# Rework of the scan's closing schedule (last two routing blocks and last tile) and of when the first two experts' weights are loaded

A Trainium2 kernel in raw Bass, reviewed for correctness before it was run.

## The reference

~~~python
import numpy as np
import jax
import jax.numpy as jnp
def _softmax(x, axis=-1):
    return jax.nn.softmax(x, axis=axis)
def _gelu(x):
    return jax.nn.gelu(x, approximate=True)
def _silu(x):
    return jax.nn.silu(x)
def _sigmoid(x):
    return jax.nn.sigmoid(x)
def _layernorm(x, axis=-1, eps=1e-05):
    m = jnp.mean(x, axis=axis, keepdims=True)
    v = jnp.var(x, axis=axis, keepdims=True)
    return (x - m) / jnp.sqrt(v + eps)
def _scatter_add(tgt, idx, src, axis=0):
    return tgt.at[idx].add(src)
def _segment_sum(src, seg, n):
    return jax.ops.segment_sum(src, seg, n)
kernel_name = 'mk_seq_preln_d2_jaxref_r8_e4fa82'
def setup_inputs(seed: int=0):
    np.random.seed(seed)
    _w = jnp.asarray
    def _L0_attn_setup():
        import jax, jax.numpy as jnp
        import numpy as np
        DIM = 256
        STATE = 64
        DT_RANK = 128
        CHUNK = 64
        key = jax.random.key(seed)
        ks = jax.random.split(key, 8)
        B, L, D, N, R = (4, 256, DIM, STATE, DT_RANK)
        x = jax.random.normal(ks[0], (B, L, D), dtype=jnp.float32)
        norm_w = jnp.ones((D,), jnp.float32)
        norm_b = jnp.zeros((D,), jnp.float32)
        x_proj_w = jax.random.normal(ks[1], (R + 2 * N, D), jnp.float32) * (1.0 / np.sqrt(D))
        dt_proj_w = jax.random.normal(ks[2], (D, R), jnp.float32) * (1.0 / np.sqrt(R))
        dt_proj_b = jax.random.normal(ks[3], (D,), jnp.float32) * 0.01
        A_log = jnp.log(jnp.tile(jnp.arange(1, N + 1, dtype=jnp.float32)[None, :], (D, 1)))
        D_param = jnp.ones((D,), jnp.float32)
        out_proj_w = jax.random.normal(ks[4], (D, D), jnp.float32) * (1.0 / np.sqrt(D))
        return {'x': x, 'norm_w': norm_w, 'norm_b': norm_b, 'x_proj_w': x_proj_w, 'dt_proj_w': dt_proj_w, 'dt_proj_b': dt_proj_b, 'A_log': A_log, 'D_param': D_param, 'out_proj_w': out_proj_w}
    _L0_attn_in = _L0_attn_setup()
    def _L0_ffn_setup():
        import jax, jax.numpy as jnp
        import numpy as np
        import math
        D_MODEL = 256
        D_FF = 1024
        NUM_EXPERTS = 8
        TOP_K = 2
        CAPACITY_FACTOR = 1.25
        BATCH, SEQ = (4, 256)
        def _moe_forward(x, Wg, w1, w2):
            B, T, d = x.shape
            S = B * T
            E, K = (NUM_EXPERTS, TOP_K)
            C = math.ceil(CAPACITY_FACTOR * S * K / E)
            xr = x.reshape(S, d)
            probs = jax.nn.softmax(xr @ Wg, axis=-1)
            gate_vals, expert_idx = jax.lax.top_k(probs, K)
            flat_e = expert_idx.reshape(-1)
            oh = jax.nn.one_hot(flat_e, E, dtype=jnp.int32)
            pos = jnp.sum((jnp.cumsum(oh, axis=0) - 1) * oh, axis=1)
            kept = pos < C
            i = jnp.arange(S * K)
            slot = i % K * S + i // K
            sentinel = S * K
            pos_w = jnp.where(kept, pos, C)
            dispatch_mask = jnp.full((E, C), sentinel, dtype=jnp.int32)
            dispatch_mask = dispatch_mask.at[flat_e, pos_w].set(slot.astype(jnp.int32), mode='drop')
            combine_weights = (gate_vals * kept.reshape(S, K)).T
            dispatched = xr[dispatch_mask.reshape(-1) % S].reshape(E, C, d)
            h = jax.nn.relu(jnp.einsum('ecd,edf->ecf', dispatched, w1))
            expert_out = jnp.einsum('ecf,efd->ecd', h, w2)
            rerouted = jnp.zeros((S * K + 1, d), dtype=expert_out.dtype)
            rerouted = rerouted.at[dispatch_mask.reshape(-1)].set(expert_out.reshape(-1, d))
            rerouted = rerouted[:-1].reshape(K, S, d)
            out = jnp.einsum('ks,ksm->sm', combine_weights, rerouted)
            return out.reshape(B, T, d)
        key = jax.random.key(seed)
        k1, k2, k3, k4 = jax.random.split(key, 4)
        x = jax.random.normal(k1, (BATCH, SEQ, D_MODEL), dtype=jnp.float32)
        Wg = jax.random.normal(k2, (D_MODEL, NUM_EXPERTS), dtype=jnp.float32) * 0.02
        w1 = jax.random.normal(k3, (NUM_EXPERTS, D_MODEL, D_FF), dtype=jnp.float32) * 0.02
        w2 = jax.random.normal(k4, (NUM_EXPERTS, D_FF, D_MODEL), dtype=jnp.float32) * 0.02
        return {'x': x, 'Wg': Wg, 'w1': w1, 'w2': w2}
    _L0_ffn_in = _L0_ffn_setup()
    def _L1_attn_setup():
        import jax, jax.numpy as jnp
        import numpy as np
        D_MODEL = 256
        N_HEADS = 16
        D_K = D_MODEL // N_HEADS
        EPS = 1e-06
        key = jax.random.key(seed)
        ks = jax.random.split(key, 9)
        s = 1.0 / np.sqrt(D_MODEL)
        return {'x': jax.random.normal(ks[0], (4, 512, D_MODEL), dtype=jnp.float32), 'Wq': jax.random.normal(ks[1], (D_MODEL, D_MODEL), dtype=jnp.float32) * s, 'bq': jnp.zeros((D_MODEL,), dtype=jnp.float32), 'Wk': jax.random.normal(ks[2], (D_MODEL, D_MODEL), dtype=jnp.float32) * s, 'bk': jnp.zeros((D_MODEL,), dtype=jnp.float32), 'Wv': jax.random.normal(ks[3], (D_MODEL, D_MODEL), dtype=jnp.float32) * s, 'bv': jnp.zeros((D_MODEL,), dtype=jnp.float32), 'Wo': jax.random.normal(ks[4], (D_MODEL, D_MODEL), dtype=jnp.float32) * s, 'bo': jnp.zeros((D_MODEL,), dtype=jnp.float32)}
    _L1_attn_in = _L1_attn_setup()
    def _L1_ffn_setup():
        import jax, jax.numpy as jnp
        import numpy as np
        DIM_IN = 256
        DIM_HIDDEN = 1024
        key = jax.random.key(seed)
        k_x, k_g, k_u, k_d = jax.random.split(key, 4)
        s_in = 1.0 / np.sqrt(DIM_IN)
        s_hid = 1.0 / np.sqrt(DIM_HIDDEN)
        x = jax.random.normal(k_x, (4, 256, DIM_IN), dtype=jnp.float32)
        w_gate = jax.random.uniform(k_g, (DIM_HIDDEN, DIM_IN), jnp.float32, -s_in, s_in)
        w_up = jax.random.uniform(k_u, (DIM_HIDDEN, DIM_IN), jnp.float32, -s_in, s_in)
        w_down = jax.random.uniform(k_d, (DIM_IN, DIM_HIDDEN), jnp.float32, -s_hid, s_hid)
        return {'x': x, 'w_gate': w_gate, 'w_up': w_up, 'w_down': w_down}
    _L1_ffn_in = _L1_ffn_setup()
    _d = {'L0_attn_x': _L0_attn_in['x'], 'L0_attn_norm_w': _L0_attn_in['norm_w'], 'L0_attn_norm_b': _L0_attn_in['norm_b'], 'L0_attn_x_proj_w': _L0_attn_in['x_proj_w'], 'L0_attn_dt_proj_w': _L0_attn_in['dt_proj_w'], 'L0_attn_dt_proj_b': _L0_attn_in['dt_proj_b'], 'L0_attn_A_log': _L0_attn_in['A_log'], 'L0_attn_D_param': _L0_attn_in['D_param'], 'L0_attn_out_proj_w': _L0_attn_in['out_proj_w'], 'L0_ffn_Wg': _L0_ffn_in['Wg'], 'L0_ffn_w1': _L0_ffn_in['w1'], 'L0_ffn_w2': _L0_ffn_in['w2'], 'L1_attn_Wq': _L1_attn_in['Wq'], 'L1_attn_bq': _L1_attn_in['bq'], 'L1_attn_Wk': _L1_attn_in['Wk'], 'L1_attn_bk': _L1_attn_in['bk'], 'L1_attn_Wv': _L1_attn_in['Wv'], 'L1_attn_bv': _L1_attn_in['bv'], 'L1_attn_Wo': _L1_attn_in['Wo'], 'L1_attn_bo': _L1_attn_in['bo'], 'L1_ffn_w_gate': _L1_ffn_in['w_gate'], 'L1_ffn_w_up': _L1_ffn_in['w_up'], 'L1_ffn_w_down': _L1_ffn_in['w_down']}
    _x0 = _d['L0_attn_x']
    _d['L0_attn_x'] = jax.random.normal(jax.random.fold_in(jax.random.key(seed), 1), (2, 1024, 256), dtype=_x0.dtype)
    del _x0
    return _d
def reference(L0_attn_x, L0_attn_norm_w, L0_attn_norm_b, L0_attn_x_proj_w, L0_attn_dt_proj_w, L0_attn_dt_proj_b, L0_attn_A_log, L0_attn_D_param, L0_attn_out_proj_w, L0_ffn_Wg, L0_ffn_w1, L0_ffn_w2, L1_attn_Wq, L1_attn_bq, L1_attn_Wk, L1_attn_bk, L1_attn_Wv, L1_attn_bv, L1_attn_Wo, L1_attn_bo, L1_ffn_w_gate, L1_ffn_w_up, L1_ffn_w_down):
    def _L0_attn_ref(x, norm_w, norm_b, x_proj_w, dt_proj_w, dt_proj_b, A_log, D_param, out_proj_w):
        import jax, jax.numpy as jnp
        import numpy as np
        DIM = 256
        STATE = 64
        DT_RANK = 128
        CHUNK = 64
        B, L, D = x.shape
        N = STATE
        mu = jnp.mean(x, axis=-1, keepdims=True)
        var = jnp.var(x, axis=-1, keepdims=True)
        xn = (x - mu) / jnp.sqrt(var + 1e-05) * norm_w + norm_b
        proj = xn @ x_proj_w.T
        R = dt_proj_w.shape[1]
        delta, B_ssm, C_ssm = jnp.split(proj, [R, R + N], axis=-1)
        delta = jax.nn.softplus(delta @ dt_proj_w.T + dt_proj_b)
        A = -jnp.exp(A_log)
        c_idx = jnp.arange(L) % CHUNK
        C_used = C_ssm[:, c_idx, :]
        def step(h, inp):
            dt, b, xt, c = inp
            dA = jnp.exp(dt[:, :, None] * A)
            h = dA * h + dt[:, :, None] * b[:, None, :] * xt[:, :, None]
            y = jnp.einsum('bdn,bn->bd', h, c)
            return (h, y)
        h0 = jnp.zeros((B, D, N), x.dtype)
        xs = (jnp.moveaxis(delta, 1, 0), jnp.moveaxis(B_ssm, 1, 0), jnp.moveaxis(xn, 1, 0), jnp.moveaxis(C_used, 1, 0))
        _, ys = jax.lax.scan(step, h0, xs)
        y = jnp.moveaxis(ys, 0, 1)
        return (y + x * D_param) @ out_proj_w.T
    def _L0_ffn_ref(x, Wg, w1, w2):
        import jax, jax.numpy as jnp
        import numpy as np
        import math
        D_MODEL = 256
        D_FF = 1024
        NUM_EXPERTS = 8
        TOP_K = 2
        CAPACITY_FACTOR = 1.25
        BATCH, SEQ = (4, 256)
        def _moe_forward(x, Wg, w1, w2):
            B, T, d = x.shape
            S = B * T
            E, K = (NUM_EXPERTS, TOP_K)
            C = math.ceil(CAPACITY_FACTOR * S * K / E)
            xr = x.reshape(S, d)
            probs = jax.nn.softmax(xr @ Wg, axis=-1)
            gate_vals, expert_idx = jax.lax.top_k(probs, K)
            flat_e = expert_idx.reshape(-1)
            oh = jax.nn.one_hot(flat_e, E, dtype=jnp.int32)
            pos = jnp.sum((jnp.cumsum(oh, axis=0) - 1) * oh, axis=1)
            kept = pos < C
            i = jnp.arange(S * K)
            slot = i % K * S + i // K
            sentinel = S * K
            pos_w = jnp.where(kept, pos, C)
            dispatch_mask = jnp.full((E, C), sentinel, dtype=jnp.int32)
            dispatch_mask = dispatch_mask.at[flat_e, pos_w].set(slot.astype(jnp.int32), mode='drop')
            combine_weights = (gate_vals * kept.reshape(S, K)).T
            dispatched = xr[dispatch_mask.reshape(-1) % S].reshape(E, C, d)
            h = jax.nn.relu(jnp.einsum('ecd,edf->ecf', dispatched, w1))
            expert_out = jnp.einsum('ecf,efd->ecd', h, w2)
            rerouted = jnp.zeros((S * K + 1, d), dtype=expert_out.dtype)
            rerouted = rerouted.at[dispatch_mask.reshape(-1)].set(expert_out.reshape(-1, d))
            rerouted = rerouted[:-1].reshape(K, S, d)
            out = jnp.einsum('ks,ksm->sm', combine_weights, rerouted)
            return out.reshape(B, T, d)
        return _moe_forward(x, Wg, w1, w2)
    def _L1_attn_ref(x, Wq, bq, Wk, bk, Wv, bv, Wo, bo):
        import jax, jax.numpy as jnp
        import numpy as np
        D_MODEL = 256
        N_HEADS = 16
        D_K = D_MODEL // N_HEADS
        EPS = 1e-06
        b, n, _ = x.shape
        h, d = (N_HEADS, D_K)
        def proj(W, bias):
            y = jnp.einsum('bnm,dm->bnd', x, W) + bias
            return y.reshape(b, n, h, d).transpose(0, 2, 1, 3)
        Q = jax.nn.relu(proj(Wq, bq))
        K = jax.nn.relu(proj(Wk, bk))
        V = proj(Wv, bv)
        pos = jnp.arange(n, dtype=x.dtype)
        decay = jnp.exp(-pos / n)[None, None, :, None]
        Q = Q * decay
        K = K * decay
        KV = jnp.einsum('bhnd,bhne->bhde', K, V)
        Ksum = K.sum(axis=2)
        Z = 1.0 / (jnp.einsum('bhnd,bhd->bhn', Q, Ksum)[..., None] + EPS)
        out = jnp.einsum('bhnd,bhde->bhne', Q, KV) * Z
        out = out.transpose(0, 2, 1, 3).reshape(b, n, h * d)
        return jnp.einsum('bnm,dm->bnd', out, Wo) + bo
    def _L1_ffn_ref(x, w_gate, w_up, w_down):
        import jax, jax.numpy as jnp
        import numpy as np
        DIM_IN = 256
        DIM_HIDDEN = 1024
        gate = jnp.einsum('bsd,hd->bsh', x, w_gate)
        up = jnp.einsum('bsd,hd->bsh', x, w_up)
        gated = jax.nn.silu(gate) * up
        return jnp.einsum('bsh,dh->bsd', gated, w_down)
    x = L0_attn_x
    x = x + _L0_attn_ref(_layernorm(x, axis=-1), L0_attn_norm_w, L0_attn_norm_b, L0_attn_x_proj_w, L0_attn_dt_proj_w, L0_attn_dt_proj_b, L0_attn_A_log, L0_attn_D_param, L0_attn_out_proj_w)
    x = x + _L0_ffn_ref(_layernorm(x, axis=-1), L0_ffn_Wg, L0_ffn_w1, L0_ffn_w2)
    x = x + _L1_attn_ref(_layernorm(x, axis=-1), L1_attn_Wq, L1_attn_bq, L1_attn_Wk, L1_attn_bk, L1_attn_Wv, L1_attn_bv, L1_attn_Wo, L1_attn_bo)
    x = x + _L1_ffn_ref(_layernorm(x, axis=-1), L1_ffn_w_gate, L1_ffn_w_up, L1_ffn_w_down)
    return x
_drawn_inputs = setup_inputs
def setup_inputs(seed=0):
    import zlib
    import numpy as np
    out = dict(_drawn_inputs(seed))
    spreads = {'L0_attn_norm_w': (1.0, 0.2),
     'L0_attn_norm_b': (0.0, 0.1),
     'L0_attn_D_param': (1.0, 0.6),
     'L1_attn_bq': (0.0, 2.0),
     'L1_attn_bk': (0.0, 2.0),
     'L1_attn_bv': (0.0, 0.789),
     'L1_attn_bo': (0.0, 0.8)}
    factors = {'L0_attn_dt_proj_b': 8.0,
     'L0_ffn_Wg': 8.0,
     'L0_ffn_w1': 8.0,
     'L0_ffn_w2': 8.0,
     'L1_attn_Wq': 8.0,
     'L1_attn_Wk': 8.0,
     'L1_attn_Wv': 8.0,
     'L1_attn_Wo': 4.392,
     'L1_ffn_w_gate': 5.389,
     'L1_ffn_w_up': 5.174,
     'L1_ffn_w_down': 5.188}
    for name, (base, spread) in spreads.items():
        noise = np.random.default_rng([zlib.crc32(name.encode()), seed]).standard_normal(out[name].shape)
        drawn = base * np.exp(spread * noise) if base else spread * noise
        out[name] = jnp.asarray(drawn.astype(out[name].dtype))
    for name, factor in factors.items():
        out[name] = (out[name] * factor).astype(out[name].dtype)
    return out
~~~

## The kernel before

This version passed the check below.

Parts that the change does not touch are left out, as marked.

~~~python
from contextlib import ExitStack
from math import gcd
import numpy as np
import concourse.bass as bass
from concourse import mybir
P = 128
F32 = mybir.dt.float32
BF16 = mybir.dt.bfloat16
U32 = mybir.dt.uint32
ALU = mybir.AluOpType
ACT = mybir.ActivationFunctionType
AX = mybir.AxisListType
BATCH, SEQ, D = 2, 1024, 256
TOK = BATCH * SEQ
TILES = TOK // P
DH = D // P
RANK, STATE, CSPAN = 128, 64, 64
EXPERTS, FF = 8, 1024
CAP = -(-5 * TOK * 2 // (4 * EXPERTS))
SLOTS = EXPERTS * CAP
ST = CAP // P
FT = FF // P
HEADS, DK = 16, 16
TOKEN, TOP, GATE = D, D + 1, D + 3
DX = D + 5
EPS = 1e-5
# ... lines 27 to 39 left out
class Kit:
    def __init__(self, nc, ctx):
# ... lines 42 to 44 left out
        psum = ctx.enter_context(nc.psum_tensor("psum", [P, 8 * 512], F32))
# ... lines 46 to 50 left out
    def sem(self, name):
        if name not in self.named:
            self.named[name] = self.ctx.enter_context(self.nc.semaphore("s_" + name))
        return self.named[name]
    def sb(self, name, shape, dt=F32, ctx=None):
        return (ctx or self.ctx).enter_context(self.nc.sbuf_tensor(name, shape, dt))
    def dram(self, name, shape, dt=F32):
        return self.nc.dram_tensor(name, shape, dt).ap()
class BankTable:
    def __init__(self, k, banks, keys):
        self.of, count = {}, k.products
        for u, key in enumerate(keys):
            b = u % banks
            self.of[key] = (b, count[b])
            count[b] += 1
        self.full = [k.sem(f"full{b}") for b in range(banks)]
        self.evac = [k.sem(f"evac{b}") for b in range(banks)]
# ... lines 68 to 83 left out
T = 64
CHUNKS = TOK // T
CPB = SEQ // T
G = 16
GROUPS = P // G
ROWG = 4
RCH = P // ROWG
LAG = 2
S = 8
BLKS = T // S
DECAY_PAIRS = ((0, 0), (0, 1), (0, 2), (1, 0), (1, 1), (2, 0))
INPUT_PAIRS = ((0, 0), (0, 1), (0, 2), (1, 0), (1, 1), (2, 0))
MOVED = ((0, 3), (3, 2), (5, 1))
NP = len(INPUT_PAIRS)
PAIR_ROWS = NP * DH
ROWS = S * PAIR_ROWS
UT = 2
UNIT = UT * P
UNITS = TOK // UNIT
CPU = UNIT // T
WIDE = DH * UNIT
def build(nc, a, out):
    with ExitStack() as ctx:
        k = Kit(nc, ctx)
        sem = k.sem
        s = dict(parts_d=k.dram("parts_d", [NP, DH, P, TOK], BF16),
# ... lines 110 to 112 left out
                 ident=k.sb("ident", [P, P]), eps=k.sb("eps", [P, 1]), eps_sq=k.sb("eps_sq", [P, 1]),
                 slots=k.sb("slots", [P, 2, TILES], U32), shared=k.sb("shared", [P, P * P // 2]),
                 one=k.sb("one", [P, 1]))
        cols = k.sb("cols", [P, 5, DH])
        s |= dict(zip(("norm_w", "norm_b", "dt_b", "bq", "bv"), (cols[:, i, :] for i in range(5))))
        s["cols"] = cols
        k.pool.q.memset(s["eps"][:, :], EPS)
        k.pool.q.memset(s["eps_sq"][:, :], EPS * EPS)
        k.pool.q.memset(s["one"][:, :], 1.0).then_inc(sem("ones"), 1)
        with ExitStack() as scan_ctx:
            sb = lambda name, shape, dt=F32: k.sb(name, shape, dt, scan_ctx)
            s |= dict(cmat=sb("cmat", [P, BATCH, CSPAN]), cstat=sb("cstat", [P, CSPAN // 4, 32]),
                      rows=sb("rows", [P, 2, RCH, T], BF16), xl=sb("r_xl", [P, NR, DX]),
                      xdiag=sb("xdiag", [P, 2, BLKS, S // 2, P, 2], BF16), bstat=sb("bstat", [P, 2, BLKS, P], BF16),
                      astat=s["shared"][:, :].bitcast(BF16).rearrange("p (c m) -> p c m", m=P),
                      w_proj=sb("w_proj", [P, DH, RANK + 2 * STATE]), w_dt=sb("w_dt", [P, D]),
                      mean_neg=sb("mean_neg", [P, TILES]), rstd=sb("rstd", [P, 2, TILES]))
# ... lines 130 to 148 left out
LOADS = ((("dt", 0), ("dt", 1), ("dt", 2), ("dt", 3), ("b", 0), ("b", 1)), (("x", 0), ("x", 1)), (("x", 2), ("x", 3)))
# ... lines 150 to 168 left out
ROWS_LD, TOKENS_LD = 16 * ROWG, 16 * (S // 2 + DH)
B_ST, DT_ST, X_ST = 16 * 3, 16 * 5, 16 * 5
# ... lines 171 to 196 left out
FIRST_T, REST_T = slice(0, T), slice(T, UNIT)
FIRST_P, REST_P = slice(0, T // 2), slice(T // 2, P)
# ... lines 199 to 204 left out
CLEARED = {what: n + 1 for n, what in enumerate(("a_parts", "x_parts", "bstat", "rows", *(f"astat{g}" for g in range(ROWG)),
# ... lines 206 to 434 left out
            ins.then_inc(sem("p_b"), 1)
            pe.wait_ge(sem("p_delta_out"), 1)
            for dh in range(DH):
                ins = pe.q.matmul(dt_half(dh), w_dt[:, dh * P:(dh + 1) * P], s["delta"], start=True, stop=True)
            ins.then_inc(sem("u_pt"), 1)
            project_c(pe, s, bank_c[:, 0:CSPAN]).then_inc(sem("p_c"), 1)
            pe.wait_ge(sem("u_dtx"), 1)
            turn_inputs(pe, s, bank_tx).then_inc(sem("u_px"), 1)
        on_sp()
        on_pool()
        on_act()
        on_dve()
        on_pe()
def project_c(pe, s, to):
    for h in range(DH):
        for dh in range(DH):
            ins = pe.q.matmul(to[STATE * h:STATE * (h + 1), :], s["w_proj"][:, dh, RANK + STATE:], s["uxn"][:, dh, 0:CSPAN],
                              start=dh == 0, stop=dh == 1)
    return ins
def turn_inputs(pe, s, bank):
    for n in range(4):
        odd, dh = divmod(n, DH)
        ins = pe.q.transpose(bank[:, n * P:(n + 1) * P], s["ur"][:, dh, odd:UNIT:2], s["ident"][:, :])
    return ins
IDLE_ROUTED = 14
def unread_products(pe, ident, bank, n):
    for _ in range(n):
        pe.q.matmul(bank, ident[:, :], ident[:, :].unsqueeze(1).broadcast_to([P, 4, P]), start=True, stop=True)
TOTAL = CHUNKS * GROUPS
NB = 4
NR = 4
HS = 4
ZEROS = 4
CT = P // T
Y_SEL = 16 * 4
Y_STEPS = ((0,), (1,), (), (2,), (), (3,))
PE_WORK = {"y": 4, "u_turn": 4, "u_proj": 6, "u_dt": 4, "u_tx": 4, "tr": 2, "yT": 2, "yT2": 2, "proj": 4}
Y_OUT, Y_PICK = 7, 9
TILE_END = ((3, 3, "yT"), (4, 4, "yT2"), (5, 5, "yt"), (8, 6, "proj"), (8, 6, "proj2"), (10, 8, "resid"))
ROUTED = ((0, 4), (4, 4), (8, 4), (12, 3), (15, 1))
NORM = ("stats", "aggr", "log", "rstd", "norm")
CHOOSE = ("logit", "top", "index", "sub", "exp", "float", "hot", "ind")
WEIGH = ("sum", "inv", "gate")
SETTLE = ("pick", "where", "kept", "slot")
def router_steps(blk):
    n = ROUTED[blk][1]
    yield [("stats",), ("aggr",), ("log",)]
    yield [("rstd",)]
    for i in range(0, n, 2):
# ... lines 484 to 487 left out
    yield [("mm_last", n - 1)]
    yield from ([(name,)] for name in (*CHOOSE, *WEIGH, "rank", *SETTLE, "count"))
    for i in range(n):
        for j in range(2):
            yield [("scatter", i, j)]
def unit_steps(u):
    yield [("u_norm",)]
# ... lines 495 to 512 left out
Z_WRITE = {"tr": "xt", "mm_last": "logit", "rank": "pick", "yT": "yt", "proj": "resid", "first": "first_out",
           "u_turn": "u_xn", "u_proj": "u_take", "u_dt": "u_relu", "u_tx": "u_xhi"}
Z_DONE = {v: x for x, v in Z_WRITE.items()}
AT_PACE = {*Z_WRITE, *Z_DONE, "scatter"}
def scan_schedule():
    routing, z, open_z, ending = [], 0, False, False
    units = [(u, list(unit_steps(u))) for u in range(1, UNITS)]
    opens = lambda c, j: j in ((1, 3, 5) if c < 3 else (1, 3) if c % 2 else (4, 6))
    def stamp(name, *args):
        nonlocal z, open_z
        if name in Z_WRITE:
# ... lines 524 to 531 left out
        return (name, *args)
    def advance(work, c=CHUNKS, j=4):
        if work:
            n, steps = work[0]
# ... lines 536 to 539 left out
            for name, *args in steps.pop(0):
                yield stamp(name, n, *args)
            if not steps:
                work.pop(0)
    def finish(i, what):
        nonlocal ending
        if what == "yT":
            ending = True
        yield stamp(what, i)
        if what == "resid":
            ending = False
            if i + 2 < TILES:
                yield ("load_epilogue", i + 2)
            for b, (first, n) in enumerate(ROUTED[:-2]):
                if i == first + n - 1:
                    routing.append((b, list(router_steps(b))))
    for gi in range(TOTAL + LAG):
        c, j = divmod(gi, GROUPS)
        if gi < TOTAL:
            starts = j == 0 and c % CPB
            yield ("stream", gi)
            if starts:
                yield stamp("first_out", c)
        elif gi < TOTAL + LAG:
            yield ("scan", gi - LAG)
        if gi == TOTAL:
            yield ("skip_in", TILES - 1)
        yield from advance(units, c, j)
        yield from advance(routing, c, j)
        if c >= CHUNKS - 4 and routing and not any(name in AT_PACE for name, *args in routing[0][1][0]):
            yield from advance(routing, c, j)
        c_read, step = divmod(gi - LAG, GROUPS)
        c_read -= 1
        if 0 <= c_read < CHUNKS and step < len(Y_STEPS) and Y_STEPS[step]:
            yield ("y", c_read, Y_STEPS[step])
        for at, what in ((Y_OUT, "y_out"), (Y_PICK, "y_sel")):
            ended, rest = divmod(gi - LAG - GROUPS - at, GROUPS)
            if rest == 0 and 0 <= ended < CHUNKS - 1:
                yield (what, ended)
        if gi >= GROUPS * CT and (gi - LAG - Y_OUT) % (GROUPS * CT) == 0 and gi < TOTAL:
            yield ("skip_in", (gi - LAG - Y_OUT) // (GROUPS * CT) - 1)
        for at, at_last, what in TILE_END:
            for i in range(TILES - 1):
                if gi == GROUPS * (CT * (i + 1)) + LAG + Y_OUT + (at if i < TILES - 2 else at_last):
                    yield from finish(i, what)
        if j == GROUPS - 1 and (c + 1) % CPB and c + 1 < CHUNKS:
            yield stamp("first", c + 1)
        if j < len(LOADS) and 1 <= c < CHUNKS - 1:
            yield ("load_parts", c + 1, j)
        if gi == GROUPS + 2:
            yield from (("load_epilogue", 0), ("load_weights",))
        if gi == 2 * GROUPS + 2:
            yield ("load_epilogue", 1)
        if j == GROUPS // 2 and 2 <= c < 2 + 2 * ZEROS:
            yield ("zero_slots", c - 2)
    while routing:
        yield from advance(routing)
    b3, b4 = len(ROUTED) - 2, len(ROUTED) - 1
    yield ("y_sel", CHUNKS - 2)
    yield ("load_experts",)
    yield from ((name, b3) for name in NORM)
    for js in (js for js in Y_STEPS if js):
        yield ("y", CHUNKS - 1, js)
    yield ("turn", b3)
    yield ("y_out", CHUNKS - 1)
    yield ("turned", b3)
    yield stamp("yT", TILES - 1)
    yield stamp("yT2", TILES - 1)
    yield stamp("yt", TILES - 1)
    yield from (("score", b3, i) for i in range(ROUTED[b3][1]))
    yield stamp("proj", TILES - 1)
    yield stamp("proj2", TILES - 1)
    yield from ((name, b3) for name in CHOOSE if name != "exp")
    yield ("rank", b3)
    yield stamp("resid", TILES - 1)
    yield from ((name, b4) for name in NORM)
    yield ("exp", b3)
    yield from (("turn", b4), ("turned", b4), ("score", b4, 0))
    yield from ((name, b3) for name in (*WEIGH, *SETTLE, "count"))
    yield from (("scatter", b3, i, j) for i in range(ROUTED[b3][1]) for j in range(2))
    yield from ((name, b4) for name in CHOOSE)
    yield ("rank", b4)
    yield from ((name, b4) for name in (*WEIGH, *SETTLE))
    yield from (("scatter", b4, i, j) for i in range(ROUTED[b4][1]) for j in range(2))
def unread_after(schedule):
    work, gi = [0] * (TOTAL + LAG), 0
    for kind, *x in schedule:
        if kind == "stream":
            gi = x[0]
        elif kind == "y_sel" and x[0] == CHUNKS - 2:
            break
        work[gi] += PE_WORK.get(kind, 0)
    return [max(0, 3 - w) for w in work]
def selective_scan(k, a, s):
    pe, act, dve, pool, sp, sem = k.pe, k.act, k.dve, k.pool, k.sp, k.sem
    ident, eps, slots = s["ident"], s["eps"], s["slots"]
    with ExitStack() as ctx:
        sb = lambda name, shape, dt=F32: k.sb(name, shape, dt, ctx)
        h = sb("h", [P, HS, P // 2, T])
        x1o, xl = sb("x1o", [P, NR, D]), s["xl"]
        logit_, top_, less_, prob_ = (sb("r_" + n, [P, NR, EXPERTS]) for n in ("logit", "top", "less", "prob"))
        hot_, own_ = sb("r_hot", [P, NR, 2, EXPERTS]), sb("r_own", [P, NR, 2, EXPERTS])
        xt = sb("r_xt", [P, 2, DH, P])
        tri_f, tri = xl[:, 0, 0:2 * P].rearrange("p (a b) -> p a b", b=P), sb("r_tri", [P, 2, P], BF16)
# ... lines 644 to 669 left out
        n_carried = lambda gi: gi + 1 - GROUPS * (gi // (GROUPS * CPB) + 1)
        block_of = {first + i: blk for blk, (first, n) in enumerate(ROUTED) for i in range(n)}
        half_slot = lambda c, half: (2 * c + half) % HS
        first_d = lambda j, half: 64 * (j // 4) + 32 * half + 8 * (j % 4)
# ... lines 674 to 689 left out
        last_rows = decay[:, 0:2, :, :].rearrange("p n d t -> p (n d t)")[:, 0:NR * DX].rearrange("p (i x) -> p i x", x=DX)
        rows_of = lambda blk: (last_rows if blk in ends else xl)[:, ROUTED[blk][0] % NR:ROUTED[blk][0] % NR + ROUTED[blk][1], :]
        per_d = lambda bank: bank.rearrange("p (d t) -> p d t", t=T)
        flat = lambda t: t.rearrange("p i e -> p (i e)")
        ends = {len(ROUTED) - 2: (3, 5), len(ROUTED) - 1: (4, 1)}
        logits_at = lambda blk: k.banks[ends[blk][0]][:, 0:NR * EXPERTS] if blk in ends else bank_z[:, 320:320 + NR * EXPERTS]
        ranks_at = lambda blk: k.banks[ends[blk][1]][:, 0:NR * EXPERTS] if blk in ends else bank_z[:, 256:256 + NR * EXPERTS]
        turn_bank = lambda blk, i: k.banks[2 if blk == len(ROUTED) - 1 else i // 2][:, 256 * (i % 2):256 * (i % 2) + 256]
        last_xt = decay[:, 2:4, :, :].rearrange("p n d t -> p (n d t)")[:, 0:NR * DH * P].rearrange("p (i h t) -> p i h t", h=DH, t=P)
        xt_of = lambda blk, i: (last_xt[:, NR - 1 if blk == len(ROUTED) - 1 else i] if blk in ends else xt[:, i % 2])
        def on_sp():
            def load_epilogue(i):
# ... lines 702 to 707 left out
            for kind, *x in schedule:
# ... lines 709 to 740 left out
                    sp.wait_ge(sem("y_out"), c + 1)
                    if c >= CT:
                        sp.wait_ge(sem("yT"), c // CT)
                    for e in range(4):
                        sp.q.dma_start(y_sb[e:P:4, c % CT, :], y_raw[e:P:4, c % CT, e, :]).then_inc(sem(f"y_sel{c % CT}"), 16)
                elif kind == "load_epilogue":
                    load_epilogue(x[0])
                elif kind == "load_weights":
                    for tile, name, done in weights:
                        sp.q.dma_start(tile, a[name]).then_inc(sem(done), 16)
                elif kind == "zero_slots":
                    sp.wait_ge(sem("cleared"), CLEARED["cstat"])
                    if x[0] < ZEROS:
                        n, rows = x[0], SLOTS // ZEROS
                        sp.q.dma_start(s["disp_d"][rows * n:rows * (n + 1), :].rearrange("(p r) d -> p r d", p=P),
                                       zero.unsqueeze(1).broadcast_to([P, rows // P, DX])
                                       ).then_inc(sem("zeros"), 16)
                    else:
                        n, rows = x[0] - ZEROS, 2 * TOK // ZEROS
                        sp.q.dma_start(s["picked_d"][rows * n:rows * (n + 1), :].rearrange("(p r) d -> p r d", p=P),
                                       zero[:, 0:D].unsqueeze(1).broadcast_to([P, rows // P, D])
                                       ).then_inc(sem("picked_zeros"), 16)
                elif kind == "load_experts":
                    sp.wait_ge(sem("inputs"), TOTAL)
                    for e in range(2):
                        for w, name in zip(expert_weights(s["shared"]), ("w1", "w2")):
                            sp.q.dma_start(w[:, e], a[name][e]).then_inc(sem(f"w_expert{e}"), 16)
            for i in range(NR):
                sp.wait_ge(sem(f"x1_st{i}"), 16 * (TILES // NR))
            sp.wait_ge(sem("scattered"), 32 * TILES)
        def on_pe():
            def stay_awake(n, bank):
                for _ in range(n):
                    pe.q.matmul(bank, s["astat"][:, 0, :], s["astat"][:, 0:4, :].rearrange("p c m -> p (c m)"), start=True, stop=True)
            def decays(gi):
                c, j = divmod(gi, GROUPS)
                if c == 0 and j < GROUPS // 2:
                    pe.wait_ge(sem("rows_first"), ROWS_LD // 2)
                else:
                    pe.wait_ge(sem(f"rows_ld{c % 2}"), ROWS_LD * (c // 2 + 1))
                if gi:
                    pe.wait_ge(sem("exp"), 2 * gi)
                for i in range(8):
                    for half in range(2):
                        g, q = divmod(first_d(j, half) + i, RCH)
                        strip = slice(32 * g, 32 * (g + 1))
                        ins = pe.q.matmul(bank_a[half][:, i * T:(i + 1) * T], s["astat"][strip, RCH * g + q, :],
                                          rows[strip, c % 2, q, :], start=True, stop=True)
                ins.then_inc(sem("prod"), 1)
            def stream(gi):
                c, j = divmod(gi, GROUPS)
# ... lines 792 to 833 left out
            for kind, *x in schedule:
# ... lines 835 to 838 left out
                elif kind == "first":
# ... lines 840 to 843 left out
                    pe.q.matmul(bank_z[:, 384:512], bstat[0:n, c % 2, 0, :], xdiag[0:n, c % 2, 0, 0, :, 0], start=True, stop=True
                                ).then_inc(sem("first"), 1)
                elif kind in ("yT", "yT2"):
                    c, th = x[0], int(kind == "yT2")
                    if kind == "yT":
                        pe.wait_ge(sem("z_free"), x[1])
# ... lines 850 to 898 left out
                elif kind == "tr":
                    blk, i, z = x
                    at = ROUTED[blk][0] % NR
                    pe.wait_ge(normed.sem, blk + 1)
                    pe.wait_ge(sem("route_w"), 64)
# ... lines 904 to 907 left out
                elif kind == "turn":
                    blk = x[0]
                    at = ROUTED[blk][0] % NR
                    pe.wait_ge(sem("exp"), 2 * TOTAL)
                    pe.wait_ge(sem("scan"), TOTAL)
                    pe.wait_ge(normed.sem, blk + 1)
                    for i in range(ROUTED[blk][1]):
                        for dh in range(DH):
                            ins = pe.q.transpose(turn_bank(blk, i)[:, dh * P:(dh + 1) * P],
                                                 rows_of(blk)[:, i, dh * P:(dh + 1) * P], ident[:, :])
                    ins.then_inc(sem("r_turn"), 1)
                elif kind in ("mm", "mm_last", "score"):
                    blk, i = x[0:2]
                    if kind == "score":
                        pe.wait_ge(sem("r_turned"), blk - len(ROUTED) + 3)
                    else:
                        pe.wait_ge(sem("z_free"), x[2])
                    for dh in range(DH):
                        ins = pe.q.matmul(logits_at(blk)[:, EXPERTS * i:EXPERTS * (i + 1)], xt_of(blk, i)[:, dh, :],
                                          wg[:, dh, :], start=dh == 0, stop=dh == 1)
                    if i == ROUTED[blk][1] - 1:
                        ins.then_inc(sem("r_logit"), 1)
                elif kind == "rank":
                    blk, (first, n) = x[0], ROUTED[x[0]]
                    at = first % NR
                    if blk not in ends:
# ... lines 934 to 942 left out
                    pe.q.matmul(ranks, tri[:, 1, :], before[:, :].unsqueeze(1).broadcast_to([P, n, EXPERTS]),
                                start=False, stop=True).then_inc(sem("r_rank"), 1)
            unread_products(pe, ident, bank_y, IDLE_ROUTED)
        def on_act():
            wait_prologue(k, act)
# ... lines 948 to 954 left out
            def exps(gi):
                for half in range(2):
# ... lines 957 to 959 left out
                    act.q.activation(decay[:, gi % NB, 8 * half:8 * half + 8, :], per_d(bank_a[half]), ACT.Exp
                                     ).then_inc(sem("exp"), 1)
            def hand_on(gi):
                if gi // GROUPS % CPB:
# ... lines 964 to 980 left out
            for kind, *x in schedule:
# ... lines 982 to 1082 left out
                elif kind == "log":
                    first, n = ROUTED[x[0]]
                    at = first % NR
                    sds.up()
                    act.wait_ge(sds.sem, sds.n)
                    act.q.activation(log[:, at:at + n], mom[:, at:at + n, 1], ACT.Ln, bias=eps[:, 0:1]).then_inc(sem("r_log"), 1)
                elif kind == "rstd":
                    first, n = ROUTED[x[0]]
                    at = first % NR
                    act.wait_ge(sem("r_log"), x[0] + 1)
                    act.q.activation(rstd[:, at:at + n], log[:, at:at + n], ACT.Exp, scale=-0.5).then_inc(sem("r_rstd"), 1)
                elif kind == "xt":
# ... lines 1095 to 1097 left out
                    if i:
                        act.q.copy(logit_[:, ROUTED[blk][0] % NR + i - 1, :], logits_at(blk)[:, EXPERTS * (i - 1):EXPERTS * i])
                    act.q.copy(xt_of(*x[0:2]).rearrange("p h t -> p (h t)"), bank_z[:, 0:2 * P]).then_inc(sem("z_free"), 1)
                elif kind == "turned":
                    blk = x[0]
                    act.wait_ge(sem("r_turn"), blk - len(ROUTED) + 3)
                    for i in range(ROUTED[blk][1]):
                        ins = act.q.copy(xt_of(blk, i).rearrange("p h t -> p (h t)"), turn_bank(blk, i))
                    ins.then_inc(sem("r_turned"), 1)
                elif kind == "exp":
                    first, n = ROUTED[x[0]]
                    at = first % NR
                    subs.up()
                    act.wait_ge(subs.sem, subs.n)
                    act.q.activation(prob_[:, at:at + n, :], less_[:, at:at + n, :], ACT.Exp).then_inc(sem("r_exp"), 1)
        def on_dve():
# ... lines 1114 to 1135 left out
            for kind, *x in schedule:
# ... lines 1137 to 1139 left out
                if kind == "scan":
                    scan(*x)
                    continue
                if kind.startswith("u_") or kind in ("resid", "skip_in", "y", "y_out", "y_sel", "yT", "yT2", "yt", "proj", "load_parts", "load_epilogue", "load_experts",
                            "load_weights", "zero_slots", "proj2", "first",
                            "first_out", "scale", "tr", "xt", "mm", "mm_last", "turn", "turned", "score", "log", "rstd", "exp", "rank", "scatter"):
                    continue
                blk, args = x[0], x[1:]
                first, n = ROUTED[blk]
                at, n3, tiles = first % NR, n * EXPERTS, slice(first, first + n)
                logit, less, prob, top, hot, own_place, ind = (
# ... lines 1151 to 1239 left out
                elif kind == "slot":
                    settle()
                    dve.q.tensor_tensor(row[:, :, GATE:GATE + 2], share, kept, ALU.mult)
                    dve.q.tensor_tensor(slots[:, :, tiles].rearrange("p j t -> p t j"), slot_at, over, ALU.add
                                        ).then_inc(sem("r_slot"), 1)
                elif kind == "count":
                    done(dve.q.tensor_reduce(here[:, :], ind.rearrange("p i e -> p e i"), AX.X, ALU.add))
                    settle()
                    dve.q.tensor_tensor(before[:, :], before[:, :], here[:, :], ALU.add).then_inc(sem("r_count"), 1)
        def on_pool():
# ... lines 1250 to 1253 left out
            for kind, *x in schedule:
                if kind == "stream":
# ... lines 1256 to 1260 left out
                    first = decay[:, gi % NB, :, 0]
                    pool.wait_ge(sem("exp"), 2 * gi + 2)
                    if c % CPB:
                        n, whole = n_carried(gi), carry[:, gi % NB, :]
# ... lines 1265 to 1334 left out
                elif kind == "scale":
                    blk, i = x
                    first, n = ROUTED[blk]
                    at = first % NR
                    if i == 0:
# ... lines 1340 to 1350 left out
                    if i + 2 == n:
                        ins.then_inc(sem("r_normed"), 1)
                elif kind == "scatter":
                    blk, i, j = x
                    first, t = ROUTED[blk][0], ROUTED[blk][0] + i
                    pool.wait_ge(sem("zeros"), 16 * ZEROS)
                    pool.wait_ge(sem("r_slot"), blk + 1)
# ... lines 1358 to 1366 left out
        on_pool()
def expert_weights(shared):
    half = P * P // 4
    return (shared[:, 0:half].rearrange("p (e h f) -> p e h f", e=2, h=DH),
            shared[:, half:].rearrange("p (e f d) -> p e f d", e=2, f=FT))
TAILED = (EXPERTS - 2, EXPERTS - 1)
def experts(k, a, s, ctx, later, xl):
    pe, act, dve, pool, sp, sem = k.pe, k.act, k.dve, k.pool, k.sp, k.sem
    sb = lambda name, shape, dt=F32: k.sb(name, shape, dt, ctx)
    w1, w2 = expert_weights(s["shared"])
    xd = sb("xd", [P, 2, ST, DX])
    second = sb("second", [P, EXPERTS, ST])
    gate = sb("gate", [P, EXPERTS, ST])
    to_f, to = sb("to_f", [P, EXPERTS, ST]), sb("to", [P, EXPERTS, ST], U32)
    xdt = sb("xdt", [P, 2, DH, CAP])
    hid = sb("hid", [P, 2, FT, CAP])
    eo = sb("eo", [P, 2, ST, D])
    half_cap = CAP // 2
    ident = s["ident"]
    t_keys = lambda e: [("t", e, dh, first, n) for dh in range(DH) for first, n in ((0, 4), (4, 1))]
    u_keys = lambda e: [("u", e, f, c) for f in range(FT) for c in range(1 if e in TAILED else 2)]
    d_keys = lambda e: [("d", e, st) for st in range(ST - 1 if e in TAILED else ST)]
    tail_u = lambda e: [("u", e, f, 1) for f in range(FT)]
    tail_d = lambda e: ("d", e, ST - 1)
    order = t_keys(0)
    for e in range(EXPERTS):
        order += u_keys(e) + (t_keys(e + 1) if e + 1 < EXPERTS else []) + d_keys(e)
    on_act = {key for u, key in enumerate(order) if u % 2 == 0}
    order_tail = [key for e in TAILED for key in tail_u(e)] + [tail_d(e) for e in TAILED]
    table = BankTable(k, 8, order + order_tail)
    def columns(key):
        _, e, _, c = key
        if e in TAILED:
            return slice(P * (ST - 1), CAP) if c else slice(0, P * (ST - 1))
        return slice(c * half_cap, (c + 1) * half_cap)
    def weights_here(q, e, name):
        if e < 2:
            q.wait_ge(sem(f"w_expert{e}"), 32)
        else:
            q.wait_ge(sem(f"{name}_ld{e % 2}"), 16 * (e // 2))
    def on_pe():
        def transposes(e):
            pe.wait_ge(sem(f"xd_ld{e % 2}"), 16 * (e // 2 + 1))
            for key in t_keys(e):
                _, _, dh, first, n = key
                pe.wait_ge(*table.is_free(key))
                for j in range(n):
                    ins = pe.q.transpose(table.bank(key)[:, j * P:(j + 1) * P],
                                         xd[:, e % 2, first + j, dh * P:(dh + 1) * P], ident[:, :])
                ins.then_inc(*table.fulls(key))
        def up(e, keys):
            weights_here(pe, e, "w1")
            for key in t_keys(e):
                pe.wait_ge(*table.is_evac(key))
            for key in keys:
                _, _, f, c = key
                cols = columns(key)
                pe.wait_ge(*table.is_free(key))
                for dh in range(DH):
                    ins = pe.q.matmul(table.bank(key)[:, 0:cols.stop - cols.start], w1[:, e % 2, dh, f * P:(f + 1) * P],
                                      xdt[:, e % 2, dh, cols], start=dh == 0, stop=dh == 1)
                ins.then_inc(*table.fulls(key))
        def down(e, u_done, keys):
            weights_here(pe, e, "w2")
            for key in u_done:
                pe.wait_ge(*table.is_evac(key))
            for key in keys:
                st = key[2]
                pe.wait_ge(*table.is_free(key))
                for f in range(FT):
                    ins = pe.q.matmul(table.bank(key)[:, 0:D], hid[:, e % 2, f, st * P:(st + 1) * P],
                                      w2[:, e % 2, f, :], start=f == 0, stop=f == FT - 1)
                ins.then_inc(*table.fulls(key))
        transposes(0)
# ... lines 1441 to 1501 left out
                wait_room(dve, key)
                dve.wait_ge(*table.is_full(key))
                if key[0] == "u":
                    dve.q.tensor_scalar(dst, table.bank(key)[:, 0:n], 0.0, None, ALU.max).then_inc(*table.evacs(key))
                elif key[0] == "d":
                    dve.wait_ge(sem("slot_info"), key[1] + 1)
                    dve.q.tensor_scalar(dst, table.bank(key)[:, 0:n], gate[:, key[1], key[2]:key[2] + 1], None, ALU.mult
                                        ).then_inc(*table.evacs(key))
                else:
                    dve.q.tensor_copy(dst, table.bank(key)[:, 0:n]).then_inc(*table.evacs(key))
    def on_sp():
        def load(e):
            if e >= 2:
                sp.wait_ge(*table.is_full(t_keys(e - 2)[-1]))
                sp.wait_ge(sem("slot_info"), e - 1)
            sp.q.dma_start(xd[:, e % 2, :, :],
                           s["disp_d"][e * CAP:(e + 1) * CAP, :].rearrange("(s p) d -> p s d", p=P)
                           ).then_inc(sem(f"xd_ld{e % 2}"), 16)
            if e >= 2:
                sp.wait_ge(*table.is_full(u_keys(e - 2)[-1]))
                sp.q.dma_start(w1[:, e % 2, :, :], a["w1"][e]).then_inc(sem(f"w1_ld{e % 2}"), 16)
                sp.wait_ge(*table.is_full(d_keys(e - 2)[-1]))
                sp.q.dma_start(w2[:, e % 2, :, :], a["w2"][e]).then_inc(sem(f"w2_ld{e % 2}"), 16)
        load(0)
        load(1)
        later()
        for e in range(2, EXPERTS):
            load(e)
    def on_pool():
        def scatter(key, done):
            _, e, st = key
            pool.wait_ge(sem("slot_info"), e + 1)
            pool.wait_ge(*table.is_evac(key))
            pool.q.indirect_dma_start(
                out=s["picked_d"], out_offset=bass.IndirectOffsetOnAxis(ap=to[:, e, st:st + 1], axis=0),
                in_=eo[:, e % 2, st, :], in_offset=None, bounds_check=2 * TOK - 1, oob_is_err=False
            ).then_inc(sem(done), 16)
        pool.q.memset(xl[:, :, :, D:D + 1], 1.0).then_inc(sem("xl_ones"), 1)
        pool.wait_ge(sem("picked_zeros"), 16 * ZEROS)
        for e in range(EXPERTS):
            for key in d_keys(e):
                scatter(key, f"eo_st{e % 2}")
        for e in TAILED:
            scatter(tail_d(e), "eo_tail")
    on_sp()
    on_pe()
    on_act_engine(order)
    on_dve()
    on_pool()
    return (lambda: on_act_engine(order_tail[:-1])), (lambda: on_act_engine(order_tail[-1:]))
# ... lines 1552 to 1572 left out
NT = 4
BLOCKS = TILES // NT
PER_SEQ = TILES // BATCH
SECOND = [("ready", 0), ("tr", ("a", 0)), ("qkv", 0), ("value_bias", 0), ("norm", ("a", 1)), ("tr", ("a", 1)), ("ready", 2), ("qkv", 1), ("bias", 0), ("bias", 1), ("heads", 0),
# ... lines 1577 to 1585 left out
def second_products():
    for step, x in SECOND:
        if step == "tr":
            yield from (("t", x, dh) for dh in range(DH))
        elif step == "qkv":
            yield from (("q", x, hh) for hh in range(2))
            yield from (("k", i) for i in range(NT * x, NT * x + NT))
        elif step in ("value_bias", "turn", "join", "fold", "den"):
            yield (step, x)
        elif step == "rec":
            yield from (("rec", x, hh) for hh in range(2))
        elif step == "ao":
            yield from (("ao", i) for i in range(NT * x, NT * x + NT))
        elif step == "gate_up":
            yield from (("g", x, f, j) for f in range(FT) for j in range(2))
        elif step == "down":
            yield from (("d", i) for i in range(NT * x, NT * x + NT))
def second_layer(k, s, ctx, x1, wts, early, tail, out):
    pe, act, dve, pool, sp, sem = k.pe, k.act, k.dve, k.pool, k.sp, k.sem
# ... lines 1605 to 1617 left out
    sil = sb("sil", [P, 2, 512])
    gt = s["shared"].rearrange("p (b f t) -> p b f t", b=2, f=FT)
    o = sb("o", [P, 2, NT, D])
    out_v = out.rearrange("b (i p) d -> p (b i) d", p=P)
# ... lines 1622 to 2041 left out
def lay_out(v):
# ... lines 2043 to 2059 left out
    pos = np.arange(SEQ, dtype=np.float32)
    decay = np.exp(-pos / np.float32(SEQ)).astype(np.float32)
    head = np.arange(P) // DK
    bk, bo = (v["L1_attn_" + n] for n in ("bk", "bo"))
    z |= {
# ... lines 2065 to 2072 left out
        "w_gate8": v["L0_ffn_Wg"].reshape(DH, P, EXPERTS).transpose(1, 0, 2),
        "w1": v["L0_ffn_w1"].reshape(EXPERTS, DH, P, FF).transpose(0, 2, 1, 3),
        "w2": v["L0_ffn_w2"].reshape(EXPERTS, FT, P, D).transpose(0, 2, 1, 3),
        "wq": halves_t(v["L1_attn_Wq"]),
        "wkv": halves_t(np.concatenate([v["L1_attn_Wk"], v["L1_attn_Wv"]])),
# ... lines 2078 to 2083 left out
def kernel(**inputs):
    import concourse.bacc as bacc
    from concourse.bass_utils import run_bass_kernel_spmd
    arrays = lay_out({k: np.asarray(v) for k, v in inputs.items()})
    nc = bacc.Bacc("TRN2", target_bir_lowering=False, num_devices=1)
    aps = {k: nc.dram_tensor("in_" + k, x.shape, mybir.dt.from_np(x.dtype), kind="ExternalInput").ap()
           for k, x in arrays.items()}
    out = nc.dram_tensor("out", [BATCH, SEQ, D], F32, kind="ExternalOutput").ap()
# ... lines 2092 to 2095 left out
~~~

## The change

The change shortens the hand-over from the selective scan to the experts. Routing block b3 now runs its exp, weighing, settling and scatters before the last tile's residual, so its scatters start earlier and block b4 is left with less behind it. Only expert 0's `w1` is prefetched during the scan. The other first weights are queued around the loads of `xd`, and every expert uses the same `w1_ld`/`w2_ld` semaphores. Fewer idle matrix products are issued while the routing finishes.

~~~diff
--- before.py
+++ after.py
@@ -455,9 +455,9 @@
     for n in range(4):
         odd, dh = divmod(n, DH)
         ins = pe.q.transpose(bank[:, n * P:(n + 1) * P], s["ur"][:, dh, odd:UNIT:2], s["ident"][:, :])
     return ins
-IDLE_ROUTED = 14
+IDLE_ROUTED = 10
 def unread_products(pe, ident, bank, n):
     for _ in range(n):
         pe.q.matmul(bank, ident[:, :], ident[:, :].unsqueeze(1).broadcast_to([P, 4, P]), start=True, stop=True)
 TOTAL = CHUNKS * GROUPS
@@ -561,11 +561,11 @@
             if starts:
                 yield stamp("first_out", c)
         elif gi < TOTAL + LAG:
             yield ("scan", gi - LAG)
+        yield from advance(units, c, j)
         if gi == TOTAL:
             yield ("skip_in", TILES - 1)
-        yield from advance(units, c, j)
         yield from advance(routing, c, j)
         if c >= CHUNKS - 4 and routing and not any(name in AT_PACE for name, *args in routing[0][1][0]):
             yield from advance(routing, c, j)
         c_read, step = divmod(gi - LAG, GROUPS)
@@ -603,21 +603,20 @@
     yield ("turn", b3)
     yield ("y_out", CHUNKS - 1)
     yield ("turned", b3)
     yield stamp("yT", TILES - 1)
-    yield stamp("yT2", TILES - 1)
     yield stamp("yt", TILES - 1)
     yield from (("score", b3, i) for i in range(ROUTED[b3][1]))
     yield stamp("proj", TILES - 1)
     yield stamp("proj2", TILES - 1)
-    yield from ((name, b3) for name in CHOOSE if name != "exp")
+    yield from ((name, b3) for name in CHOOSE)
     yield ("rank", b3)
+    yield from ((name, b3) for name in (*WEIGH, *SETTLE))
+    yield from (("scatter", b3, i, j) for i in range(ROUTED[b3][1]) for j in range(2))
     yield stamp("resid", TILES - 1)
     yield from ((name, b4) for name in NORM)
-    yield ("exp", b3)
+    yield ("count", b3)
     yield from (("turn", b4), ("turned", b4), ("score", b4, 0))
-    yield from ((name, b3) for name in (*WEIGH, *SETTLE, "count"))
-    yield from (("scatter", b3, i, j) for i in range(ROUTED[b3][1]) for j in range(2))
     yield from ((name, b4) for name in CHOOSE)
     yield ("rank", b4)
     yield from ((name, b4) for name in (*WEIGH, *SETTLE))
     yield from (("scatter", b4, i, j) for i in range(ROUTED[b4][1]) for j in range(2))
@@ -761,11 +760,10 @@
                                        zero[:, 0:D].unsqueeze(1).broadcast_to([P, rows // P, D])
                                        ).then_inc(sem("picked_zeros"), 16)
                 elif kind == "load_experts":
                     sp.wait_ge(sem("inputs"), TOTAL)
-                    for e in range(2):
-                        for w, name in zip(expert_weights(s["shared"]), ("w1", "w2")):
-                            sp.q.dma_start(w[:, e], a[name][e]).then_inc(sem(f"w_expert{e}"), 16)
+                    w1, _ = expert_weights(s["shared"])
+                    sp.q.dma_start(w1[:, 0], a["w1"][0]).then_inc(sem("w1_ld0"), 16)
             for i in range(NR):
                 sp.wait_ge(sem(f"x1_st{i}"), 16 * (TILES // NR))
             sp.wait_ge(sem("scattered"), 32 * TILES)
         def on_pe():
@@ -1399,12 +1397,9 @@
         if e in TAILED:
             return slice(P * (ST - 1), CAP) if c else slice(0, P * (ST - 1))
         return slice(c * half_cap, (c + 1) * half_cap)
     def weights_here(q, e, name):
-        if e < 2:
-            q.wait_ge(sem(f"w_expert{e}"), 32)
-        else:
-            q.wait_ge(sem(f"{name}_ld{e % 2}"), 16 * (e // 2))
+        q.wait_ge(sem(f"{name}_ld{e % 2}"), 16 * (e // 2 + 1))
     def on_pe():
         def transposes(e):
             pe.wait_ge(sem(f"xd_ld{e % 2}"), 16 * (e // 2 + 1))
             for key in t_keys(e):
@@ -1522,9 +1517,12 @@
                 sp.q.dma_start(w1[:, e % 2, :, :], a["w1"][e]).then_inc(sem(f"w1_ld{e % 2}"), 16)
                 sp.wait_ge(*table.is_full(d_keys(e - 2)[-1]))
                 sp.q.dma_start(w2[:, e % 2, :, :], a["w2"][e]).then_inc(sem(f"w2_ld{e % 2}"), 16)
         load(0)
+        sp.q.dma_start(w2[:, 0], a["w2"][0]).then_inc(sem("w2_ld0"), 16)
         load(1)
+        sp.q.dma_start(w1[:, 1], a["w1"][1]).then_inc(sem("w1_ld1"), 16)
+        sp.q.dma_start(w2[:, 1], a["w2"][1]).then_inc(sem("w2_ld1"), 16)
         later()
         for e in range(2, EXPERTS):
             load(e)
     def on_pool():
~~~

## The check

The check is the build for the chip, then a run in the instruction-level simulator with its race detector on. The run must end, and the outputs must be finite and agree with the reference within bounds. The ways it can end:

A. it passes
B. a data race: two accesses to the same memory (SBUF, PSUM or DRAM) that nothing orders, a PSUM bank conflict among them
C. a semaphore race: a wait that different increments can meet, or an increment or clear that is not ordered with a wait and can change what the wait sees
D. deadlock or hang: instructions wait on each other for ever, whether the build finds the cycle, the simulator stops, or the run times out
E. NaN or inf turns up in an output or on the way
F. wrong values: finite, but they differ from the reference by more than the check allows
G. a read of memory that was never written or still holds another tile's data, or an access out of bounds
H. the build refuses the kernel: no space, an operand or instruction that the hardware rules do not allow, or a check of the builder such as low-precision accumulation
I. the chip stops the program with an error

## The review, before the run

**Expert weights: counts.** `w1_ld0` now gets 16 from expert 0 in `load_experts`, then 16 each from experts 2, 4 and 6. `w2_ld0`, `w1_ld1` and `w2_ld1` likewise start with expert 0 or 1. The wait `16 * (e // 2 + 1)` gives 16, 32, 48, 64, which matches. The visible code leaves no wait on `w_expert{e}`.

**Two DMAs on one semaphore.** The `w1` reload for `e >= 2` follows `is_full(u_keys(e - 2)[-1])`, and that product came after PE's wait for the earlier 16. `w2` follows `is_full(d_keys(e - 2)[-1])` in the same way. No increment can stand in for another.

**`shared` against `astat`.** The remaining loads moved later in SP's stream, after the same `sp.wait_ge(sem("inputs"), TOTAL)`. They are ordered at least as well as before.

**b3 ahead of b4.** ACT's exp for b3 waits on DVE's `sub`, which needs the scores, and PE issues those before `proj`. `sum` follows exp, and `pick` follows `rank`. `count` for b3 still comes after `pick`, so `before` is not changed under b3's `rank`. It also precedes `("rank", b4)`. Blocks b3 and b4 use row slots 0..2 and 3, so they do not overlap. `subs` and `sds` still see b3 before b4. No cycle was found.

**Scatter.** The pool engine waits `r_slot >= blk + 1`. `slot` for b3 is emitted before its scatters, and the total stays at `32 * TILES`.

**`skip_in` against `advance(units)`.** The swap matters only at `gi == TOTAL`, when the units must already be consumed. `IDLE_ROUTED` changes only the number of unread products.

**Last tile: least trusted.** The tail used to emit `yT`, `yT2`, `yt` for `TILES - 1`. It now emits only `yT` and `yt`. The `TILE_END` loop calls `finish` for `i in range(TILES - 1)`, so tiles 0..14 get `yT2` there. Nothing else emits it for tile 15.

PE's branch is unchanged: `c, th = x[0], int(kind == "yT2")`. `yT` handles `th = 0`, and `yT2` handles the second 64-token chunk of the 128-token tile (`CT = 2`). `PE_WORK` charges two products to each. So the second half of tile 15 is never turned into `bank_z`, unless a hidden special case makes `yT` do both halves.

The semaphore matters more. SP guards reuse of `y_sb` with `sp.wait_ge(sem("yT"), c // CT)`, so the count is one per tile, not one per half. Both halves of `y_sb` are guarded by that count, and `yt` must not read before the second half is written. The increment therefore belongs on `yT2`'s last instruction.

SP itself needs at most `30 // 2 = 15`, because the last `y_sel` is for `CHUNKS - 2 = 30`. Tiles 0..14 supply those 15. ACT's `yt` for tile 15 should need 16, and only 15 arrive.

ACT would then stop at `yt`. That release of `bank_z` never comes, so PE stops at `proj`, whose stamp waits on `z_free`. `resid` never runs, so `x1_st` and b4's scatters stay short. SP then waits for ever.

Each engine runs its own stream and meets the others only through semaphores (the Trainium skill, "Trainium Architecture — The Big Picture"), so nothing else can release ACT.

If the increment instead sat on `yT`, ACT would copy a half of `bank_z` left by an earlier user. Tile 15 would then be wrong but finite. The PE and ACT bodies for these steps are not shown, and that is the remaining uncertainty.

Chances: A 9%, B 4%, C 1%, D 73%, E 1%, F 8%, G 3%, H 1%, I 0%.

Forecast: D

## The result

The version deadlocked.

~~~text
DeadlockException: Deadlock detected!
simulate(): machine quiescent with 20 timeline(s) still parked — deadlock:
  core 0 I-1057: parked on SemWait { wait: SyncWait { sync_type: semaphore, id: 160, ant_name: Some("s_z_free"), wait_mode: sem_ge_imm, wait_value: Some(108), wait_reg: None }, receive_overhead_ns: 0 }
  core 0 I-13559: parked on SemWait { wait: SyncWait { sync_type: semaphore, id: 160, ant_name: Some("s_z_free"), wait_mode: sem_ge_imm, wait_value: Some(107), wait_reg: None }, receive_overhead_ns: 12 }
  core 0 I-14818: parked on SemWait { wait: SyncWait { sync_type: semaphore, id: 194, ant_name: Some("s_r_exp"), wait_mode: sem_ge_imm, wait_value: Some(4), wait_reg: None }, receive_overhead_ns: 7 }
  core 0 I-14820: parked on DeviceAcquire { device: Engine { engine: DVE, component: WAIT_STAGE }, role: OTHER, parts: DeviceParts { mask: 65535, mode: 0 } }
  core 0 I-14822: parked on DeviceAcquire { device: Engine { engine: DVE, component: WAIT_STAGE }, role: OTHER, parts: DeviceParts { mask: 65535, mode: 0 } }
  core 0 I-14824: parked on DeviceAcquire { device: Engine { engine: DVE, component: WAIT_STAGE }, role: OTHER, parts: DeviceParts { mask: 65535, mode: 0 } }
  core 0 I-14826: parked on DeviceAcquire { device: Engine { engine: DVE, component: WAIT_STAGE }, role: OTHER, parts: DeviceParts { mask: 65535, mode: 0 } }
  core 0 I-14828: parked on DeviceAcquire { device: Engine { engine: DVE, component: WAIT_STAGE }, role: OTHER, parts: DeviceParts { mask: 65535, mode: 0 } }
  core 0 I-14829: parked on DeviceAcquire { device: Engine { engine: DVE, component: WAIT_STAGE }, role: OTHER, parts: DeviceParts { mask: 65535, mode: 0 } }
  core 0 I-14830: parked on DeviceAcquire { device: Engine { engine: DVE, component: WAIT_STAGE }, role: OTHER, parts: DeviceParts { mask: 65535, mode: 0 } }
  core 0 I-14832: parked on DeviceAcquire { device: Engine { engine: DVE, component: WAIT_STAGE }, role: OTHER, parts: DeviceParts { mask: 65535, mode: 0 } }
  core 0 I-17210: parked on SemWait { wait: SyncWait { sync_type: semaphore, id: 204, ant_name: Some("s_r_slot"), wait_mode: sem_ge_imm, wait_value: Some(4), wait_reg: None }, receive_overhead_ns: 8 }
  core 0 I-3439: parked on SemWait { wait: SyncWait { sync_type: semaphore, id: 166, ant_name: Some("s_yT"), wait_mode: sem_ge_imm, wait_value: Some(16), wait_reg: None }, receive_over
~~~

## The repair

A later version passed the same check. Against the failing version:

~~~diff
--- before.py
+++ after.py
@@ -598,18 +598,19 @@
     yield ("y_sel", CHUNKS - 2)
     yield ("load_experts",)
     yield from ((name, b3) for name in NORM)
     for js in (js for js in Y_STEPS if js):
         yield ("y", CHUNKS - 1, js)
     yield ("turn", b3)
     yield ("y_out", CHUNKS - 1)
     yield ("turned", b3)
     yield stamp("yT", TILES - 1)
+    yield stamp("yT2", TILES - 1)
     yield stamp("yt", TILES - 1)
     yield from (("score", b3, i) for i in range(ROUTED[b3][1]))
     yield stamp("proj", TILES - 1)
     yield stamp("proj2", TILES - 1)
     yield from ((name, b3) for name in CHOOSE)
     yield ("rank", b3)
     yield from ((name, b3) for name in (*WEIGH, *SETTLE))
     yield from (("scatter", b3, i, j) for i in range(ROUTED[b3][1]) for j in range(2))
     yield stamp("resid", TILES - 1)
~~~

## Why

The fault is one line taken out of the schedule's tail: `yield stamp("yT2", TILES - 1)`. The `TILE_END` loop runs `for i in range(TILES - 1)`, so it emits `yT2` for tiles 0 to 14 only. After the change nothing emits it for tile 15.

PE's branch makes `yT` and `yT2` two separate steps (`th = int(kind == "yT2")`), and the tool shows a wait for `s_yT` at 16. The body of that branch is left out, so the place of the increment is inferred. Sixteen `yT` steps and fifteen `yT2` steps are scheduled, and 16 is never reached. The increment therefore comes with `yT2`, one per tile.

The `z_free` numbers confirm where things stop. The names in `Z_WRITE` occur as follows:

- `yT` 16 times and `proj` 16 times.
- `first` 30 times, for chunks 1 to 31 without 16.
- The four `u_` names 28 times over units 1 to 7, if each occurs once per unit.
- `tr` 12, `mm_last` 3 and `rank` 3 for blocks 0 to 2, if each tile has one `tr`.

The sum is 108. The last write is `proj` of tile 15 and the one before it is `yT` of tile 15. `proj` of tile 15 thus needs 107 releases, and the 107th is `yt` of tile 15. The 108th is `resid` of tile 15. Both numbers appear in the message.

In schedule order the tail reads `yT` 15 (PE), `yt` 15, `proj` 15 (PE), `exp` of b3 (ACT). `yt` releases the bank that PE wrote. DVE's loop skips `"yt"`, and neither GpSimd nor a DMA can reach PSUM (the Trainium skill, "PSUM — Partial Sum Buffer"). So `yt` falls to ACT.

PE finishes `yT` 15 and goes on. ACT stands at `yt` 15 waiting for `s_yT` at 16, an increment that no remaining step makes. PE, later in the order, stands at `proj` 15 waiting for `s_z_free` at 107, which ACT's `yt` would give.

ACT cannot reach `exp` of b3, which comes later in its stream, so DVE stays at `s_r_exp` 4. DVE therefore never reaches b3's `slot`, and Pool stays at `s_r_slot` 4, from `pool.wait_ge(sem("r_slot"), blk + 1)` with `blk` = 3. The other DVE entries are instructions queued behind the parked one. This is less a cycle than a chain hanging from one missing increment.

The repair is that one line put back between `yT` and `yt`. It cures the fault: it restores the second half of tile 15's turn as well as the increment, and does not merely lower a wait.

Everything else in the change stays in the version that passed. The new order of b3 and b4, the move of `advance(units, c, j)`, the `w1_ld`/`w2_ld` counts and `IDLE_ROUTED = 10` therefore did not cause the deadlock.

The message is cut off and shows only some of the 20 parked timelines. It does not name the engine of each semaphore wait, so the engines of the `z_free` and `yT` waits above are inferred from the code. Which engine waits for `s_z_free` at 108 is not settled.

## On a chip

The fault would hang a chip too, since no instruction in the program supplies the missing increment whatever the timing; this was not run on a chip. It rests on the schedule's code and on the Trainium skill, "Debugging Trainium Hangs", which lists unsatisfiable semaphore waits as a cause of hangs.

## The review in hindsight

The review was right in both cause and letter. The deciding step was counting who emits the removed item: "The `TILE_END` loop calls `finish` for `i in range(TILES - 1)`, so tiles 0..14 get `yT2` there. Nothing else emits it for tile 15." It then placed the increment without seeing PE's body. The SP guard `sp.wait_ge(sem("yT"), c // CT)` counts tiles, so one increment per tile must follow the second half. Its prediction "ACT's `yt` for tile 15 should need 16, and only 15 arrive" matches the tool's wait value.

One real flaw is in the aftermath. It said that "`x1_st` and b4's scatters stay short", which leaves b3's scatters out. The new schedule puts `exp` of b3 after `yt` of tile 15 in ACT's stream, so b3 is held as well. The waits for `s_r_exp` 4 and `s_r_slot` 4 show it. The shown order of the tail was enough to see this, and it did not change the forecast.

## What to carry to other kernels

When a schedule list is reordered, compare the multiset of steps before and after: every name with every tile or block, including the last trip that a loop leaves to hand-written tail code. A dropped step takes any semaphore increment it carried with it, so count increments against the largest wait for that last trip. When several engines are parked, follow each awaited value back to the first wait that no remaining step can meet; the others may only be its consequences.
